# Adjacency mixer: reworked degree column sums, output staged in the residual buffer, shorter norm chains and a retuned last-layer/build interleave

A Trainium2 kernel in raw Bass, reviewed for correctness before it was run.

## The reference

~~~python
import numpy as np
import jax
import jax.numpy as jnp
def _softmax(x, axis=-1):
    return jax.nn.softmax(x, axis=axis)
def _gelu(x):
    return jax.nn.gelu(x, approximate=True)
def _silu(x):
    return jax.nn.silu(x)
def _sigmoid(x):
    return jax.nn.sigmoid(x)
def _layernorm(x, axis=-1, eps=1e-05):
    m = jnp.mean(x, axis=axis, keepdims=True)
    v = jnp.var(x, axis=axis, keepdims=True)
    return (x - m) / jnp.sqrt(v + eps)
def _scatter_add(tgt, idx, src, axis=0):
    return tgt.at[idx].add(src)
def _segment_sum(src, seg, n):
    return jax.ops.segment_sum(src, seg, n)
kernel_name = 'mk_adj_preln_d2_adj_r2_67130c'
def setup_inputs(seed: int=0):
    np.random.seed(seed)
    _w = jnp.asarray
    def _rec_inputs():
        import jax
        import jax.numpy as jnp
        _gk = jax.random.key(seed)
        x = -0.000929 + 1 * jax.random.normal(jax.random.fold_in(_gk, 1), (8, 2048, 64), jnp.float32)
        _a = jax.random.bernoulli(jax.random.fold_in(_gk, 2), 0.00195312, (8, 2048, 2048))
        _a = jnp.logical_or(_a, jnp.swapaxes(_a, -1, -2))
        _a = jnp.logical_or(_a, jnp.eye(2048, dtype=bool))
        _af = _a.astype(jnp.float32)
        _af = _af * jax.random.uniform(jax.random.fold_in(_gk, 3), (8, 2048, 2048), jnp.float32, 0.05, 1)
        adj = _af
        return (x, adj)
    x, adj = _rec_inputs()
    def _L0_gnn_setup():
        import jax, jax.numpy as jnp
        import numpy as np
        B, N, C, R = (4, 2048, 64, 16)
        EPS = 1e-12
        key = jax.random.key(seed)
        k_x, k_w, k_u = jax.random.split(key, 3)
        x = jax.random.normal(k_x, (B, N, C), dtype=jnp.float32)
        W = jax.random.uniform(k_w, (B, N, N), dtype=jnp.float32)
        U = 0.01 * jax.random.normal(k_u, (N, R), dtype=jnp.float32)
        w_scale = jnp.asarray(1.0, dtype=jnp.float32)
        return {'x': x, 'W': W, 'U': U, 'w_scale': w_scale}
    _L0_gnn_all = _L0_gnn_setup()
    _L0_gnn_in = {k: v for k, v in _L0_gnn_all.items() if k in ('U', 'w_scale')}
    del _L0_gnn_all
    def _L1_gnn_setup():
        import jax, jax.numpy as jnp
        import numpy as np
        B, N, D, L = (128, 325, 64, 3)
        EPS = 1e-05
        key = jax.random.key(seed)
        k = jax.random.split(key, 6)
        X = jax.random.normal(k[0], (B, N, D), dtype=jnp.float32)
        adj = jax.random.uniform(k[1], (B, N, N), dtype=jnp.float32)
        limit = float(np.sqrt(6.0 / (D + D)))
        W = jax.random.uniform(k[2], (L, D, D), minval=-limit, maxval=limit, dtype=jnp.float32)
        b = jnp.zeros((L, D), dtype=jnp.float32)
        gamma = jnp.ones((L, D), dtype=jnp.float32)
        beta = jnp.zeros((L, D), dtype=jnp.float32)
        return {'X': X, 'adj': adj, 'W': W, 'b': b, 'gamma': gamma, 'beta': beta}
    _L1_gnn_all = _L1_gnn_setup()
    _L1_gnn_in = {k: v for k, v in _L1_gnn_all.items() if k in ('W', 'b', 'gamma', 'beta')}
    del _L1_gnn_all
    return {'x': x, 'adj': adj, 'L0_gnn_U': _L0_gnn_in['U'], 'L0_gnn_w_scale': _L0_gnn_in['w_scale'], 'L1_gnn_W': _L1_gnn_in['W'], 'L1_gnn_b': _L1_gnn_in['b'], 'L1_gnn_gamma': _L1_gnn_in['gamma'], 'L1_gnn_beta': _L1_gnn_in['beta']}
def reference(x, adj, L0_gnn_U, L0_gnn_w_scale, L1_gnn_W, L1_gnn_b, L1_gnn_gamma, L1_gnn_beta):
    import jax
    import jax.numpy as jnp
    def _L0_gnn_ref(x, W, U, w_scale):
        import jax, jax.numpy as jnp
        import numpy as np
        B, N, C, R = (4, 2048, 64, 16)
        EPS = 1e-12
        Ws = 0.5 * (W + jnp.swapaxes(W, -1, -2))
        A = jax.nn.sigmoid(U @ U.T)
        K = Ws * A[None, :, :]
        deg = jnp.maximum(K.sum(axis=-1), EPS)
        d = jax.lax.rsqrt(deg)
        K = K * d[:, :, None] * d[:, None, :]
        return w_scale * jnp.einsum('bnm,bmc->bnc', K, x)
    def _L1_gnn_ref(X, adj, W, b, gamma, beta):
        import jax, jax.numpy as jnp
        import numpy as np
        B, N, D, L = (128, 325, 64, 3)
        EPS = 1e-05
        h = X
        for l in range(L):
            hw = jnp.einsum('bnd,de->bne', h, W[l])
            agg = jnp.einsum('bji,bjd->bid', adj, hw) + b[l]
            y = agg + h
            mu = jnp.mean(y, axis=-1, keepdims=True)
            var = jnp.mean(jnp.square(y - mu), axis=-1, keepdims=True)
            yn = (y - mu) * jax.lax.rsqrt(var + EPS) * gamma[l] + beta[l]
            h = jax.nn.relu(yn)
        return h
    h = jnp.maximum(_layernorm(x, axis=-1), 0.0)
    x = x + _L0_gnn_ref(h, adj, L0_gnn_U, L0_gnn_w_scale)
    h = jnp.maximum(_layernorm(x, axis=-1), 0.0)
    x = x + _L1_gnn_ref(h, adj, L1_gnn_W, L1_gnn_b, L1_gnn_gamma, L1_gnn_beta)
    return x
_drawn_inputs = setup_inputs
def setup_inputs(seed=0):
    import zlib
    import numpy as np
    out = dict(_drawn_inputs(seed))
    spreads = {'L1_gnn_b': (0.0, 0.1), 'L1_gnn_gamma': (1.0, 0.2), 'L1_gnn_beta': (0.0, 0.1)}
    factors = {'L0_gnn_U': 64.0}
    for name, (base, spread) in spreads.items():
        noise = np.random.default_rng([zlib.crc32(name.encode()), seed]).standard_normal(out[name].shape)
        drawn = base * np.exp(spread * noise) if base else spread * noise
        out[name] = jnp.asarray(drawn.astype(out[name].dtype))
    for name, factor in factors.items():
        out[name] = (out[name] * factor).astype(out[name].dtype)
    return out
~~~

## The kernel before

This version passed the check below.

~~~python
import concourse.bass as bass
from concourse import mybir
from contextlib import ExitStack
def adjacency_mixer_kernel(nc, x, adj, U, w_scale, W, bias, gamma, beta, out):
    fp32 = mybir.dt.float32
    bf16 = mybir.dt.bfloat16
    ALU = mybir.AluOpType
    ACT = mybir.ActivationFunctionType
    AX = mybir.AxisListType
    B, N, C = x.shape
    R = U.shape[1]
    L = W.shape[0]
    P = 128
    T = N // P
    CH = 512
    NC = N // CH
    TC = CH // P
    HT = T // 2
    HC = HT * C
    DEG_EPS = 1e-12
    LN_EPS = 1e-5
    BUILD = [(j, c) for j in range(T) for c in range(j // TC + 1)]
    NB = len(BUILD)
    AFFINE = 4
    OUTS = 2 + 2 * L
    def build_cols(j, c):
        return min((c + 1) * TC, j + 1) * P - c * CH
    def strip(j):
        return j * (j + 1) // 2 * P
    def flipped(i, c):
        return list(range(max(TC * c, i + 1), TC * (c + 1)))
    FLIPS = [[(half, i, 2 * half + odd) for half in range(2) for i in range(T) if flipped(i, 2 * half + odd)]
             for odd in range(2)]
    NF = [len(f) for f in FLIPS]
    NF0 = [sum(half == 0 for half, _, _ in f) for f in FLIPS]
    TURNS = [min(2 * T, max(8 + 2 * min(u, TC) + max(u - TC, 0), 0)) for u in range(NB + 1)]
    LAST_LEAVES = (TURNS.index(2 * T) + 3, TURNS.index(2 * T) + 8)
    LAST_NORMS = [u + 1 for u in LAST_LEAVES]
    RING = 4
    ctx = ExitStack()
    with ctx:
        def sb(name, shape, dt=fp32):
            return ctx.enter_context(nc.sbuf_tensor(name, shape, dt))
        def sem(name):
            return ctx.enter_context(nc.semaphore(name))
        Wt = sb("adjacency", [P, T, N])
        Kt = sb("k_lower", [P, strip(T)])
        ul = sb("u_left", [P, N], bf16)
        ur = sb("u_right", [P, N], bf16)
        xr = sb("x_residual", [P, T * C])
        hA = sb("h_a", [P, T * C])
        hB = sb("h_b", [P, T * C])
        G = sb("product_out", [P, CH])
        ident = sb("ident", [P, P])
        wl = sb("weights_twice", [P, L, 2 * C])
        bs = sb("bias_rows", [P, L, C])
        gs = sb("gamma_rows", [P, L, C])
        be = sb("beta_rows", [P, L, C])
        ws = sb("w_scale_col", [P, 1])
        ones = sb("ones", [P, 32])
        expo = sb("minus_half", [P, T])
        rows = sb("row_sums", [P, T, NC])
        deg = sb("degree", [P, T])
        dis = sb("degree_rsqrt", [P, T])
        dout = sb("degree_out", [P, T])
        rd = sb("norm_times_degree", [P, T])
        mean = sb("mean", [P, HT])
        var = sb("variance", [P, 2, HT])
        rstd = sb("rstd", [P, 2, HT])
        x_var = sb("x_variance", [P, T])
        x_rstd = sb("x_rstd", [P, T])
        KIND = 8
        cat = [Kt[:, m * T * P:(m + 1) * T * P].rearrange("p (t k) -> p t k", t=T) for m in range(2)]
        u_in = hA[:, 0:T * R].rearrange("p (t r) -> p t r", t=T)
        u_rest = [hA[:, (1 + m) * T * R:(2 + m) * T * R].rearrange("p (t r) -> p t r", t=T) for m in range(2)]
        u_part = [hB[:, m * T * R // 2:(m + 1) * T * R // 2].bitcast(bf16).rearrange("p (t r) -> p t r", t=T)
                  for m in range(3)]
        x_new = Kt[:, strip(T) - T * C:strip(T)]
        h1 = Kt[:, 0:T * C]
        turned_sb = hA[:, :].rearrange("p (s n) -> p s n", s=2)
        acc = ctx.enter_context(nc.psum_tensor("acc", [P, 2, CH], fp32))
        ring = ctx.enter_context(nc.psum_tensor("ring", [P, RING, CH], fp32))
        col = ctx.enter_context(nc.psum_tensor("column_sums", [P, CH], fp32))
        yps = ctx.enter_context(nc.psum_tensor("y_psum", [P, CH], fp32))
        w_in = [sem(f"strip_in_{j}") for j in range(T)]
        u_loaded = sem("u_loaded")
        const_in = sem("const_in")
        x_in = sem("x_in")
        xr_in = sem("xr_in")
        out_stored = sem("out_stored")
        wl_zeroed = sem("wl_zeroed")
        ident_made = sem("ident_made")
        ones_made = sem("ones_made")
        u_split = sem("u_split")
        u_turned = sem("u_turned")
        u_ready = sem("u_ready")
        gate_in = sem("gate_in")
        gated = sem("gated")
        turned_in = sem("turned_in")
        summed = sem("summed")
        k_made = sem("k_made")
        cols_summed = sem("cols_summed")
        cols_out = sem("cols_out")
        cols_turned = sem("cols_turned")
        deg_made = sem("deg_made")
        dis_made = sem("dis_made")
        dh_made = sem("dh_made")
        flip_in = [sem(f"flip_in_{side}") for side in ("even", "odd")]
        flip_out = [sem(f"flip_out_{side}") for side in ("even", "odd")]
        flip_used = [sem(f"flip_used_{side}") for side in ("even", "odd")]
        acc_done = sem("acc_done")
        g_out = sem("g_out")
        y_done = sem("y_done")
        x_centred = sem("x_centred")
        x_squared = sem("x_squared")
        x_var_made = sem("x_var_made")
        x_rstd_made = sem("x_rstd_made")
        x_moved = sem("x_moved")
        centred = sem("centred")
        squared = sem("squared")
        var_made = sem("var_made")
        rstd_made = sem("rstd_made")
        h_made = sem("h_made")
        strip_free = sem("strip_free")
        affine = sem("affine_step")
        affined = sem("affined")
        result = sem("result")
        step = sem("vector_step")
        def half(ap, p):
            return ap[:, p * HC:(p + 1) * HC]
        def tiles(ap):
            return ap.rearrange("p (t c) -> p t c", c=C)
        def over_c(ap):
            return ap.unsqueeze(2).broadcast_to([P, HT, C])
        def over_t(ap):
            return ap.unsqueeze(1).broadcast_to([P, HT, C])
        reads = [h1, hA[:, :], hB[:, :]]
        writes = [hA[:, :], hB[:, :], hA[:, :]]
        block = ctx.enter_context(nc.Block())
        @block.sync
        def _(sp):
            def load_x(b, dst, loaded):
                sp.dma_start(tiles(dst), x[b].rearrange("(t p) c -> p t c", p=P)).then_inc(loaded, 16)
            def load_strip(b, j):
                sp.dma_start(Wt[:, j, :], adj[b, j * P:(j + 1) * P, :]).then_inc(w_in[j], 16)
            sp.dma_start(u_in, U.rearrange("(t p) r -> p t r", p=P)).then_inc(u_loaded, 16)
            load_x(0, x_new, x_in)
            load_strip(0, 0)
            for q in range(2):
                sp.wait_ge(wl_zeroed, 1)
                sp.dma_start(wl[q * C:(q + 1) * C, :, q * C:(q + 1) * C], W.rearrange("l d e -> d l e")).then_inc(const_in, 16)
            for rows_sb, src in ((bs, bias), (gs, gamma), (be, beta)):
                sp.dma_start(rows_sb[:, :, :], src.partition_broadcast(P)).then_inc(const_in, 16)
            sp.dma_start(ws[:, :], w_scale.partition_broadcast(P)).then_inc(const_in, 16)
            load_x(0, xr[:, :], xr_in)
            for j in range(1, T):
                load_strip(0, j)
            def store(b):
                sp.wait_ge(result, 2 * b + 2)
                sp.dma_start(out[b].rearrange("(t p) c -> p t c", p=P), tiles(hA[:, :])).then_inc(out_stored, 16)
            with sp.Fori(0, B - 1) as b:
                sp.wait_ge(centred, OUTS * b + 2)
                load_x(b + 1, x_new, x_in)
                for j in range(T):
                    if j < T - 1:
                        sp.wait_ge(strip_free, (T - 1) * b + j + 1)
                    else:
                        sp.wait_ge(acc_done, OUTS * (b + 1))
                    load_strip(b + 1, j)
                store(b)
                sp.wait_ge(out_stored, 16 * (b + 1))
                load_x(b + 1, xr[:, :], xr_in)
            store(B - 1)
            sp.wait_ge(out_stored, 16 * B)
        @block.tensor
        def _(pe):
            def product(bank, h, j, c):
                o = C * (c % 2)
                return nc.tensor.matmul(acc[o:o + C, bank, :], h[:, j * C:(j + 1) * C],
                                        Wt[:, j, c * CH:(c + 1) * CH], start=(j == 0), stop=(j == T - 1))
            def layer_step(b, l, j, halves=(0, 1)):
                for p in halves:
                    if j == 0:
                        pe.wait_ge(g_out, OUTS * b + 2 * l + p + 1)
                    if j % HT == 0:
                        pe.wait_ge(h_made, 2 * L * b + 2 * l + j // HT + 1)
                    for c in (2 * p, 2 * p + 1):
                        m = product(p, reads[l], j, c)
                    if j == T - 1:
                        m.then_inc(acc_done, 1)
                return m
            def leave(b, n):
                pe.wait_ge(g_out, OUTS * b + n + 1)
                if n == 0:
                    pe.wait_ge(deg_made, b + 1)
                else:
                    pe.wait_ge(var_made, OUTS * b + n)
                rhs = ident[:, :] if n < 2 else wl[:, (n - 2) // 2, :]
                by_chunk = yps[:, :].rearrange("p (a k c) -> p a k c", a=2, c=C)
                for k in range(TC):
                    m = nc.tensor.matmul(by_chunk[:, :, k, :], G[:, k * P:(k + 1) * P], rhs, start=True, stop=True)
                m.then_inc(y_done, 1)
            def build_transposes(b, u):
                j, c = BUILD[u]
                if c == 0:
                    pe.wait_ge(w_in[j], 16 * (b + 1))
                if u == 0:
                    pe.wait_ge(x_var_made, 2 * b + 2)
                if u >= 2 or not isinstance(b, int):
                    pe.wait_ge(summed, NB * b + u - 1)
                for k in range(build_cols(j, c) // P):
                    m = nc.tensor.transpose(ring[:, 2 + u % 2, k * P:(k + 1) * P],
                                            Wt[:, c * TC + k, j * P:(j + 1) * P], ident[:, :])
                m.then_inc(turned_in, 1)
            def build_gate(b, u):
                j, c = BUILD[u]
                n = build_cols(j, c)
                if u >= 2 or not isinstance(b, int):
                    pe.wait_ge(k_made, NB * b + u - 1)
                nc.tensor.matmul(ring[:, u % 2, 0:n], ul[:, j * P:(j + 1) * P], ur[:, c * CH:c * CH + n],
                                 start=True, stop=True).then_inc(gate_in, 1)
            def column_sums(b, j):
                pe.wait_ge(k_made, NB * b + BUILD.index((j, j // TC)) + 1)
                for c in range((j - 1) // TC + 1):
                    n = min(CH, (j - c * TC) * P)
                    m = nc.tensor.matmul(col[32 * c:32 * c + 32, 0:n], ones[:, :],
                                         Kt[:, strip(j) + c * CH:strip(j) + c * CH + n],
                                         start=(j == c * TC + 1), stop=(j == T - 1), skip_group_check=True)
                if j == T - 1:
                    m.then_inc(cols_summed, 1)
            def column_sums_after(b, u):
                if u >= 0:
                    j, c = BUILD[u]
                    if 0 < j < T - 1 and c == j // TC:
                        column_sums(b, j)
            def build_tail(b):
                column_sums(b, T - 1)
                pe.wait_ge(cols_out, 2 * b + 2)
                if not isinstance(b, int):
                    pe.wait_ge(var_made, OUTS * b)
                by_chunk = yps[:, 0:T].rearrange("p (c k) -> p c k", k=TC)
                for k in range(TC):
                    n = NC if k < TC - 1 else NC - 1
                    m = nc.tensor.matmul(by_chunk[:, 0:n, k], G[0:32 * n, k * P:(k + 1) * P],
                                         ident[0:32 * n, 0:32 * (n - 1) + 1:32], start=True, stop=True)
                m.then_inc(cols_turned, 1)
            def flip(b, p, i):
                for odd in range(2):
                    c = 2 * p + odd
                    if (p, i, c) not in FLIPS[odd]:
                        continue
                    v = FLIPS[odd].index((p, i, c))
                    if v == 0:
                        pe.wait_ge(k_made, NB * (b + 1))
                    if v >= 2:
                        pe.wait_ge(flip_out[odd], NF[odd] * b + v - 1)
                    for k, j in enumerate(flipped(i, c)):
                        m = nc.tensor.transpose(ring[:, 2 * odd + v % 2, k * P:(k + 1) * P],
                                                Kt[:, strip(j) + i * P:strip(j) + (i + 1) * P], ident[:, :])
                    m.then_inc(flip_in[odd], 1)
            def k_product(b):
                flip(b, 0, 0)
                for p in range(2):
                    for i in range(T):
                        if p == 0 and i % HT == 0:
                            pe.wait_ge(dh_made, 2 * b + i // HT + 1)
                        if i + 1 < T:
                            flip(b, p, i + 1)
                        elif p == 0:
                            flip(b, 1, 0)
                        dh = hB[:, i * C:(i + 1) * C]
                        for odd in range(2):
                            c, o = 2 * p + odd, C * odd
                            if TC * c <= i:
                                n = min(CH, (i + 1) * P - c * CH)
                                m = nc.tensor.matmul(acc[o:o + C, p, 0:n], dh,
                                                     Kt[:, strip(i) + c * CH:strip(i) + c * CH + n],
                                                     start=(i == 0), stop=(i == T - 1), skip_group_check=True)
                        if i == T - 1:
                            m.then_inc(acc_done, 1)
                        for odd in range(2):
                            c, o = 2 * p + odd, C * odd
                            if (p, i, c) in FLIPS[odd]:
                                v = FLIPS[odd].index((p, i, c))
                                lo = flipped(i, c)[0] * P - c * CH
                                pe.wait_ge(flip_out[odd], NF[odd] * b + v + 1)
                                nc.tensor.matmul(acc[o:o + C, p, lo:CH], dh, turned_sb[:, odd, 0:CH - lo],
                                                 start=(i == 0 and c > 0), stop=False, skip_group_check=True)\
                                  .then_inc(flip_used[odd], 1)
                        if p == 1 and i == 2:
                            leave(b, 0)
            def full_layer(b, l):
                for p, steps in ((0, range(0, 8)), (1, range(0, 4)), (0, range(8, 16)), (1, range(4, 16))):
                    for j in steps:
                        layer_step(b, l, j, (p,))
                        if (p, j) == (0, 2):
                            leave(b, 2 * l + 1)
                        if (p, j) == (1, 6):
                            leave(b, 2 * l + 2)
            def last_layer_turn(b, k):
                j, p = k // 2, k % 2
                if j < 3:
                    j, p = k % 3, k // 3
                if k == 3:
                    leave(b, 2 * L - 1)
                m = layer_step(b, L - 1, j, (p,))
                if p == 1 and j < T - 1:
                    m.then_inc(strip_free, 1)
            def window(b):
                turn = 0
                for u in range(NB + 1):
                    turns = TURNS[u]
                    while turn < turns - 1:
                        last_layer_turn(b, turn)
                        turn += 1
                    if u < NB:
                        build_transposes(b + 1, u)
                    while turn < turns:
                        last_layer_turn(b, turn)
                        turn += 1
                    if u > 0:
                        build_gate(b + 1, u - 1)
                        column_sums_after(b + 1, u - 3)
                    for p in range(2):
                        if u == LAST_LEAVES[p]:
                            leave(b, 2 * L + p)
                column_sums_after(b + 1, NB - 2)
                build_tail(b + 1)
            pe.wait_ge(ident_made, 2)
            for m in range(2):
                pe.wait_ge(u_split, m + 1)
                for q in range(NC):
                    if m == 1:
                        pe.wait_ge(u_ready, q + 1)
                    for k in range(TC):
                        t = nc.tensor.transpose(ring[:, q, k * P:(k + 1) * P], cat[m][:, q * TC + k, :], ident[:, :])
                    t.then_inc(u_turned, 1)
            pe.wait_ge(u_ready, 2 * NC)
            pe.wait_ge(ones_made, 1)
            for u in range(NB + 1):
                if u < NB:
                    build_transposes(0, u)
                if u > 0:
                    build_gate(0, u - 1)
                    column_sums_after(0, u - 3)
            column_sums_after(0, NB - 2)
            build_tail(0)
            with pe.Fori(0, B - 1) as b:
                k_product(b)
                for l in range(L - 1):
                    full_layer(b, l)
                window(b)
            k_product(B - 1)
            for l in range(L - 1):
                full_layer(B - 1, l)
            for k in range(2 * T):
                last_layer_turn(B - 1, k)
            leave(B - 1, 2 * L)
            leave(B - 1, 2 * L + 1)
        @block.scalar
        def _(act):
            def gate(b, u):
                j, c = BUILD[u]
                n = build_cols(j, c)
                act.wait_ge(gate_in, NB * b + u + 1)
                nc.scalar.activation(ring[:, u % 2, 0:n], ring[:, u % 2, 0:n], ACT.Sigmoid).then_inc(gated, 1)
            def square(b, n, src):
                act.wait_ge(centred, OUTS * b + n + 1)
                if n > 0:
                    act.wait_ge(var_made, OUTS * b + n)
                nc.scalar.activation(yps[:, :], src, ACT.Square).then_inc(squared, 1)
            def square_x(b, p):
                act.wait_ge(x_centred, 2 * b + p + 1)
                nc.scalar.activation(ring[:, 2 + p, :], half(x_new, p), ACT.Square).then_inc(x_squared, 1)
            def move_x(b):
                act.wait_ge(x_centred, 2 * b + 2)
                if not isinstance(b, int):
                    act.wait_ge(centred, OUTS * b)
                for p in range(2):
                    nc.scalar.activation(half(hB, p), half(x_new, p), ACT.Relu).then_inc(x_moved, 1)
            def product_out(b, n):
                act.wait_ge(acc_done, OUTS * b + n + 1)
                if n == 0:
                    act.wait_ge(cols_turned, b + 1)
                else:
                    act.wait_ge(y_done, OUTS * b + n)
                nc.scalar.activation(G[:, :], acc[:, n % 2, :], ACT.Copy).then_inc(g_out, 1)
            def cols_to_sbuf(b):
                act.wait_ge(cols_summed, b + 1)
                if not isinstance(b, int):
                    act.wait_ge(y_done, OUTS * b)
                nc.scalar.activation(G[0:96, :], col[0:96, :], ACT.Copy).then_inc(cols_out, 1)
                nc.scalar.activation(G[96:128, 0:CH - P], col[96:128, 0:CH - P], ACT.Copy).then_inc(cols_out, 1)
            def flip_to_sbuf(b, v):
                _, i, c = FLIPS[0][v]
                n = len(flipped(i, c)) * P
                act.wait_ge(flip_in[0], NF[0] * b + v + 1)
                if v > 0:
                    act.wait_ge(flip_used[0], NF[0] * b + v)
                else:
                    act.wait_ge(xr_in, 16 * (b + 1))
                nc.scalar.activation(turned_sb[:, 0, 0:n], ring[:, v % 2, 0:n], ACT.Copy).then_inc(flip_out[0], 1)
            def k_and_layers(b):
                for v in range(NF[0]):
                    flip_to_sbuf(b, v)
                    if v == NF0[0]:
                        product_out(b, 0)
                    if v == NF0[0] + 6:
                        square(b, 0, half(h1, 0))
                product_out(b, 1)
                square(b, 1, half(h1, 1))
                for l in range(L - 1):
                    for p in range(2):
                        product_out(b, 2 + 2 * l + p)
                        square(b, 2 + 2 * l + p, half(writes[l], p))
                        if (l, p) == (0, 1) and not isinstance(b, int):
                            square_x(b + 1, 0)
                            square_x(b + 1, 1)
            def last_out(b, p):
                product_out(b, 2 * L + p)
                square(b, 2 * L + p, half(writes[L - 1], p))
            square_x(0, 0)
            square_x(0, 1)
            for u in range(NB):
                gate(0, u)
                if u == 4:
                    move_x(0)
            cols_to_sbuf(0)
            with act.Fori(0, B - 1) as b:
                k_and_layers(b)
                for u in range(NB):
                    gate(b + 1, u)
                    for p in range(2):
                        if u == LAST_LEAVES[p] - 2:
                            product_out(b, 2 * L + p)
                        if u == LAST_NORMS[p]:
                            square(b, 2 * L + p, half(writes[L - 1], p))
                    if u == LAST_NORMS[1] + 2:
                        move_x(b + 1)
                cols_to_sbuf(b + 1)
            k_and_layers(B - 1)
            last_out(B - 1, 0)
            last_out(B - 1, 1)
        @block.gpsimd
        def _(pool):
            pool.memset(wl[:, :, :], 0.0).then_inc(wl_zeroed, 1)
            pool.memset(ident[:, :], 0.0).then_inc(ident_made, 1)
            pool.wait_ge(ident_made, 1)
            pool.affine_select(out=ident[:, :], in_=ident[:, :], compare_op=ALU.not_equal, fill=1.0,
                               base=0, pattern=[[-1, P]], channel_multiplier=1).then_inc(ident_made, 1)
            pool.wait_ge(ones_made, 1)
            def root(b, n):
                pool.wait_ge(var_made, OUTS * b + n + 1)
                nc.gpsimd.tensor_tensor(rstd[:, n % 2, :], var[:, n % 2, :], expo[:, 0:HT], ALU.pow).then_inc(rstd_made, 1)
            def degree_root(b, p):
                pool.wait_ge(deg_made, b + 1)
                mine = slice(p * HT, (p + 1) * HT)
                nc.gpsimd.tensor_tensor(dis[:, mine], deg[:, mine], expo[:, 0:HT], ALU.pow).then_inc(dis_made, 1)
            def last_affine(b, p):
                dst = half(writes[L - 1], p)
                pool.wait_ge(rstd_made, OUTS * b + 1 + 2 * L + p)
                a = AFFINE * b + 2 * p
                nc.gpsimd.tensor_tensor(tiles(dst), tiles(dst), over_c(rstd[:, p, :]), ALU.mult).then_inc(affine, 1)
                pool.wait_ge(affine, a + 1)
                nc.gpsimd.tensor_tensor(tiles(dst), tiles(dst), over_t(gs[:, L - 1, :]), ALU.mult).then_inc(affine, 1)
                pool.wait_ge(affine, a + 2)
                nc.gpsimd.tensor_tensor(tiles(dst), tiles(dst), over_t(be[:, L - 1, :]), ALU.add).then_inc(affined, 1)
            def x_root(b):
                for p in range(2):
                    mine = slice(p * HT, (p + 1) * HT)
                    pool.wait_ge(x_var_made, 2 * b + p + 1)
                    nc.gpsimd.tensor_tensor(x_rstd[:, mine], x_var[:, mine], expo[:, 0:HT], ALU.pow)\
                      .then_inc(x_rstd_made, 1)
            def norm_roots(b):
                for p in range(2):
                    degree_root(b, p)
                for n in range(OUTS):
                    root(b, n)
                    if n == 3 and not isinstance(b, int):
                        x_root(b + 1)
                    if n >= 2 * L:
                        last_affine(b, n - 2 * L)
            x_root(0)
            with pool.Fori(0, B - 1) as b:
                norm_roots(b)
            norm_roots(B - 1)
        STEPS_BATCH = 3 * (OUTS + 2) + 5 + 2 * 2 + 2 * L * 5 - 2 * 3
        @block.vector
        def _(dve):
            steps = [0]
            steps_before = [0]
            def link(instruction):
                steps[0] += 1
                instruction.then_inc(step, 1)
                dve.wait_ge(step, steps[0] + steps_before[0])
            def add_transposed(b, u):
                j, c = BUILD[u]
                n = build_cols(j, c)
                at = strip(j) + c * CH
                dve.wait_ge(w_in[j], 16 * (b + 1))
                dve.wait_ge(turned_in, NB * b + u + 1)
                if (j, c) == (T - 1, NC // 2):
                    dve.wait_ge(x_moved, 2 * b + 2)
                nc.vector.tensor_tensor(Kt[:, at:at + n], Wt[:, j, c * CH:c * CH + n], ring[:, 2 + u % 2, 0:n],
                                        ALU.add).then_inc(summed, 1)
            def times_gate(b, u):
                j, c = BUILD[u]
                n = build_cols(j, c)
                at = strip(j) + c * CH
                dve.wait_ge(summed, NB * b + u + 1)
                dve.wait_ge(gated, NB * b + u + 1)
                nc.vector.scalar_tensor_tensor(out=Kt[:, at:at + n], in0=Kt[:, at:at + n], scalar=1.0,
                                               in1=ring[:, u % 2, 0:n], op0=ALU.mult, op1=ALU.mult,
                                               accum_out=rows[:, j, c:c + 1]).then_inc(k_made, 1)
            def centre(src, dst, done):
                link(nc.vector.tensor_reduce(mean[:, :], tiles(src), AX.X, ALU.add))
                link(nc.vector.tensor_scalar(mean[:, :], mean[:, :], 1.0 / C, None, ALU.mult))
                nc.vector.tensor_tensor(tiles(dst), tiles(src), over_c(mean[:, :]), ALU.subtract).then_inc(done, 1)
            def variance(b, n):
                dve.wait_ge(squared, OUTS * b + n + 1)
                link(nc.vector.tensor_reduce(var[:, n % 2, :], tiles(yps[:, :]), AX.X, ALU.add))
                nc.vector.tensor_scalar(var[:, n % 2, :], var[:, n % 2, :], 1.0 / C, LN_EPS, ALU.mult, ALU.add)\
                  .then_inc(var_made, 1)
            def x_norm(b):
                dve.wait_ge(x_in, 16 * (b + 1))
                for p in range(2):
                    if p > 0:
                        dve.wait_ge(x_centred, 2 * b + 1)
                    centre(half(x_new, p), half(x_new, p), x_centred)
                for p in range(2):
                    mine = slice(p * HT, (p + 1) * HT)
                    dve.wait_ge(x_squared, 2 * b + p + 1)
                    link(nc.vector.tensor_reduce(x_var[:, mine], tiles(ring[:, 2 + p, :]), AX.X, ALU.add))
                    nc.vector.tensor_scalar(x_var[:, mine], x_var[:, mine], 1.0 / C, LN_EPS, ALU.mult, ALU.add)\
                      .then_inc(x_var_made, 1)
            def degrees(b):
                dve.wait_ge(k_made, NB * (b + 1))
                link(nc.vector.tensor_reduce(deg[:, :], rows[:, :, :], AX.X, ALU.add))
                dve.wait_ge(cols_turned, b + 1)
                link(nc.vector.tensor_tensor(deg[:, 0:T - 1], deg[:, 0:T - 1], yps[:, 0:T - 1], ALU.add))
                nc.vector.tensor_scalar(deg[:, :], deg[:, :], 0.5, DEG_EPS, ALU.mult, ALU.max).then_inc(deg_made, 1)
                dve.wait_ge(x_rstd_made, 2 * b + 2)
                dve.wait_ge(x_moved, 2 * b + 2)
                for p in range(2):
                    dve.wait_ge(dis_made, 2 * b + p + 1)
                    mine = slice(p * HT, (p + 1) * HT)
                    link(nc.vector.tensor_tensor(rd[:, mine], dis[:, mine], x_rstd[:, mine], ALU.mult))
                    h = tiles(half(hB, p))
                    nc.vector.tensor_tensor(h, h, over_c(rd[:, mine]), ALU.mult).then_inc(dh_made, 1)
                link(nc.vector.tensor_scalar(dout[:, :], dis[:, :], ws[:, 0:1], 0.5, ALU.mult, ALU.mult))
            def flip_to_sbuf(b, v):
                _, i, c = FLIPS[1][v]
                n = len(flipped(i, c)) * P
                dve.wait_ge(flip_in[1], NF[1] * b + v + 1)
                if v > 0:
                    dve.wait_ge(flip_used[1], NF[1] * b + v)
                else:
                    dve.wait_ge(xr_in, 16 * (b + 1))
                nc.vector.tensor_copy(turned_sb[:, 1, 0:n], ring[:, 2 + v % 2, 0:n]).then_inc(flip_out[1], 1)
            def first_residual(b, p):
                dve.wait_ge(y_done, OUTS * b + p + 1)
                ys, xs, hs = tiles(yps[:, :]), half(xr, p), half(h1, p)
                link(nc.vector.tensor_tensor(ys, ys, over_c(dout[:, p * HT:(p + 1) * HT]), ALU.mult))
                dve.wait_ge(xr_in, 16 * (b + 1))
                link(nc.vector.tensor_tensor(xs, yps[:, :], xs, ALU.add))
                centre(xs, hs, centred)
            def first_relu(b, p):
                hs = half(h1, p)
                dve.wait_ge(rstd_made, OUTS * b + 1 + p)
                nc.vector.scalar_tensor_tensor(out=tiles(hs), in0=tiles(hs), scalar=0.0,
                                               in1=over_c(rstd[:, p, :]), op0=ALU.max, op1=ALU.mult).then_inc(h_made, 1)
            def layer_residual(b, l, p):
                src, dst = half(reads[l], p), half(writes[l], p)
                dve.wait_ge(y_done, OUTS * b + 3 + 2 * l + p)
                link(nc.vector.tensor_tensor(dst, yps[:, :], src, ALU.add))
                link(nc.vector.tensor_tensor(tiles(dst), tiles(dst), over_t(bs[:, l, :]), ALU.add))
                centre(dst, dst, centred)
            def layer_relu(b, l, p):
                dst = half(writes[l], p)
                dve.wait_ge(rstd_made, OUTS * b + 3 + 2 * l + p)
                link(nc.vector.tensor_tensor(tiles(dst), tiles(dst), over_c(rstd[:, p, :]), ALU.mult))
                link(nc.vector.tensor_tensor(tiles(dst), tiles(dst), over_t(gs[:, l, :]), ALU.mult))
                link(nc.vector.tensor_tensor(tiles(dst), tiles(dst), over_t(be[:, l, :]), ALU.add))
                nc.vector.tensor_scalar(dst, dst, 0.0, None, ALU.max).then_inc(h_made, 1)
            def last_relu(b, p):
                dst = half(writes[L - 1], p)
                dve.wait_ge(affined, 2 * b + p + 1)
                nc.vector.scalar_tensor_tensor(out=dst, in0=dst, scalar=0.0, in1=half(xr, p),
                                               op0=ALU.max, op1=ALU.add).then_inc(result, 1)
            def norms_to_layers(b):
                for v in range(NF[1]):
                    flip_to_sbuf(b, v)
                    if v == NF0[1] + 4:
                        first_residual(b, 0)
                    if v == NF0[1] + 6:
                        variance(b, 0)
                    if v == NF0[1] + 7:
                        first_relu(b, 0)
                first_residual(b, 1)
                variance(b, 1)
                first_relu(b, 1)
                for l in range(L - 1):
                    for p in range(2):
                        layer_residual(b, l, p)
                        variance(b, 2 + 2 * l + p)
                        layer_relu(b, l, p)
                        if (l, p) == (0, 1) and not isinstance(b, int):
                            x_norm(b + 1)
            dve.wait_ge(u_loaded, 16)
            parts_l = (0, 0, 1, 1, 0, 2, 1, 2)
            parts_r = (0, 1, 0, 1, 2, 0, 2, 1)
            nc.vector.memset(expo[:, :], -0.5)
            nc.vector.memset(rows[:, :, :], 0.0)
            nc.vector.memset(ones[:, :], 1.0).then_inc(ones_made, 1)
            rest = u_in
            for m in range(3):
                link(nc.vector.tensor_copy(u_part[m], rest))
                if m < 2:
                    link(nc.vector.tensor_tensor(u_rest[m], rest, u_part[m], ALU.subtract))
                    rest = u_rest[m]
            for side, parts in enumerate((parts_l, parts_r)):
                for q, m in enumerate(parts):
                    i = nc.vector.tensor_copy(cat[side][:, :, q * R:(q + 1) * R], u_part[m])
                i.then_inc(u_split, 1)
            for side, dst in enumerate((ul, ur)):
                for q in range(NC):
                    dve.wait_ge(u_turned, side * NC + q + 1)
                    nc.vector.tensor_copy(dst[:, q * CH:(q + 1) * CH], ring[:, q, :]).then_inc(u_ready, 1)
            dve.wait_ge(const_in, 16 * 6)
            x_norm(0)
            for u in range(NB + 1):
                if u < NB:
                    add_transposed(0, u)
                if u >= 1:
                    times_gate(0, u - 1)
            degrees(0)
            before = steps[0]
            with dve.Fori(0, B - 1) as b:
                steps_before[0] = STEPS_BATCH * b
                norms_to_layers(b)
                for u in range(NB + 1):
                    if u < NB:
                        add_transposed(b + 1, u)
                    if u >= 1:
                        times_gate(b + 1, u - 1)
                    for p in range(2):
                        if u == LAST_NORMS[p]:
                            layer_residual(b, L - 1, p)
                        if u == LAST_NORMS[p] + 2:
                            variance(b, 2 * L + p)
                        if u == NB - 4 + 2 * p:
                            last_relu(b, p)
                degrees(b + 1)
                assert steps[0] - before == STEPS_BATCH, (steps[0] - before)
            steps_before[0] = STEPS_BATCH * (B - 2)
            norms_to_layers(B - 1)
            for p in range(2):
                layer_residual(B - 1, L - 1, p)
                variance(B - 1, 2 * L + p)
                last_relu(B - 1, p)
_INS = ["x", "adj", "L0_gnn_U", "L0_gnn_w_scale", "L1_gnn_W", "L1_gnn_b", "L1_gnn_gamma", "L1_gnn_beta"]
def kernel(**inputs):
    import numpy as _np
    import concourse.bacc as _bacc
    from concourse import mybir as _mybir
    from concourse.bass_utils import run_bass_kernel_spmd as _run
    nc = _bacc.Bacc("TRN2", target_bir_lowering=False, num_devices=1, dynamic_dma_scratch_size=512)
    arrays, args = {}, []
    for name in _INS:
        a = _np.ascontiguousarray(inputs[name])
        if a.ndim == 0:
            a = a.reshape(1)
        arrays[f"in_{name}_dram"] = a
        args.append(nc.dram_tensor(f"in_{name}_dram", a.shape, _mybir.dt.from_np(a.dtype), kind="ExternalInput").ap())
    shape = inputs["x"].shape
    args.append(nc.dram_tensor("out_dram", shape, _mybir.dt.float32, kind="ExternalOutput").ap())
    adjacency_mixer_kernel(nc, *args)
    r = _run(nc, [arrays], core_ids=[0])
    return r.results[0]["out_dram"]
~~~

## The change

The change takes work off the critical tail of each batch. The last strip's column sums skip the trip through `col` and `G` and are added by narrow matmuls straight into the transposed sums in `yps`, so the evacuation can begin one strip earlier. The result is written into `xr` and stored from there, so `hA` is free for the next batch's flips without waiting for the store and reload. Centring loses one vector step, the gamma multiply moves ahead of the wait for `rstd`, two `leave` calls come one step earlier, and the last layer's turns are spread over more of the build window.

~~~diff
--- before.py
+++ after.py
@@ -32,9 +32,9 @@
     FLIPS = [[(half, i, 2 * half + odd) for half in range(2) for i in range(T) if flipped(i, 2 * half + odd)]
              for odd in range(2)]
     NF = [len(f) for f in FLIPS]
     NF0 = [sum(half == 0 for half, _, _ in f) for f in FLIPS]
-    TURNS = [min(2 * T, max(8 + 2 * min(u, TC) + max(u - TC, 0), 0)) for u in range(NB + 1)]
+    TURNS = [min(2 * T, 8 + 2 * min(u, TC) + int(0.8 * max(u - TC, 0))) for u in range(NB + 1)]
     LAST_LEAVES = (TURNS.index(2 * T) + 3, TURNS.index(2 * T) + 8)
     LAST_NORMS = [u + 1 for u in LAST_LEAVES]
     RING = 4
     ctx = ExitStack()
@@ -156,9 +156,9 @@
             for j in range(1, T):
                 load_strip(0, j)
             def store(b):
                 sp.wait_ge(result, 2 * b + 2)
-                sp.dma_start(out[b].rearrange("(t p) c -> p t c", p=P), tiles(hA[:, :])).then_inc(out_stored, 16)
+                sp.dma_start(out[b].rearrange("(t p) c -> p t c", p=P), tiles(xr[:, :])).then_inc(out_stored, 16)
             with sp.Fori(0, B - 1) as b:
                 sp.wait_ge(centred, OUTS * b + 2)
                 load_x(b + 1, x_new, x_in)
                 for j in range(T):
@@ -224,26 +224,31 @@
                 for c in range((j - 1) // TC + 1):
                     n = min(CH, (j - c * TC) * P)
                     m = nc.tensor.matmul(col[32 * c:32 * c + 32, 0:n], ones[:, :],
                                          Kt[:, strip(j) + c * CH:strip(j) + c * CH + n],
-                                         start=(j == c * TC + 1), stop=(j == T - 1), skip_group_check=True)
-                if j == T - 1:
+                                         start=(j == c * TC + 1), stop=(j == T - 2), skip_group_check=True)
+                if j == T - 2:
                     m.then_inc(cols_summed, 1)
             def column_sums_after(b, u):
                 if u >= 0:
                     j, c = BUILD[u]
                     if 0 < j < T - 1 and c == j // TC:
                         column_sums(b, j)
             def build_tail(b):
-                column_sums(b, T - 1)
                 pe.wait_ge(cols_out, 2 * b + 2)
                 if not isinstance(b, int):
                     pe.wait_ge(var_made, OUTS * b)
                 by_chunk = yps[:, 0:T].rearrange("p (c k) -> p c k", k=TC)
                 for k in range(TC):
-                    n = NC if k < TC - 1 else NC - 1
-                    m = nc.tensor.matmul(by_chunk[:, 0:n, k], G[0:32 * n, k * P:(k + 1) * P],
-                                         ident[0:32 * n, 0:32 * (n - 1) + 1:32], start=True, stop=True)
+                    n = NC if k < TC - 2 else NC - 1
+                    nc.tensor.matmul(by_chunk[:, 0:n, k], G[0:32 * n, k * P:(k + 1) * P],
+                                     ident[0:32 * n, 0:32 * (n - 1) + 1:32], start=True, stop=False,
+                                     skip_group_check=True)
+                for t in range(T - 1):
+                    if t % TC == 0:
+                        pe.wait_ge(k_made, NB * b + BUILD.index((T - 1, t // TC)) + 1)
+                    m = nc.tensor.matmul(yps[:, t:t + 1], Kt[:, strip(T - 1) + t * P:strip(T - 1) + (t + 1) * P],
+                                         ones[:, 0:1], start=(t == T - 2), stop=True, skip_group_check=True)
                 m.then_inc(cols_turned, 1)
             def flip(b, p, i):
                 for odd in range(2):
                     c = 2 * p + odd
@@ -292,11 +297,11 @@
             def full_layer(b, l):
                 for p, steps in ((0, range(0, 8)), (1, range(0, 4)), (0, range(8, 16)), (1, range(4, 16))):
                     for j in steps:
                         layer_step(b, l, j, (p,))
-                        if (p, j) == (0, 2):
+                        if (p, j) == (0, 1):
                             leave(b, 2 * l + 1)
-                        if (p, j) == (1, 6):
+                        if (p, j) == (1, 5):
                             leave(b, 2 * l + 2)
             def last_layer_turn(b, k):
                 j, p = k // 2, k % 2
                 if j < 3:
@@ -389,17 +394,17 @@
                 act.wait_ge(cols_summed, b + 1)
                 if not isinstance(b, int):
                     act.wait_ge(y_done, OUTS * b)
                 nc.scalar.activation(G[0:96, :], col[0:96, :], ACT.Copy).then_inc(cols_out, 1)
-                nc.scalar.activation(G[96:128, 0:CH - P], col[96:128, 0:CH - P], ACT.Copy).then_inc(cols_out, 1)
+                nc.scalar.activation(G[96:128, 0:CH - 2 * P], col[96:128, 0:CH - 2 * P], ACT.Copy).then_inc(cols_out, 1)
             def flip_to_sbuf(b, v):
                 _, i, c = FLIPS[0][v]
                 n = len(flipped(i, c)) * P
                 act.wait_ge(flip_in[0], NF[0] * b + v + 1)
                 if v > 0:
                     act.wait_ge(flip_used[0], NF[0] * b + v)
-                else:
-                    act.wait_ge(xr_in, 16 * (b + 1))
+                elif not isinstance(b, int):
+                    act.wait_ge(result, 2 * b)
                 nc.scalar.activation(turned_sb[:, 0, 0:n], ring[:, v % 2, 0:n], ACT.Copy).then_inc(flip_out[0], 1)
             def k_and_layers(b):
                 for v in range(NF[0]):
                     flip_to_sbuf(b, v)
@@ -483,9 +488,9 @@
             x_root(0)
             with pool.Fori(0, B - 1) as b:
                 norm_roots(b)
             norm_roots(B - 1)
-        STEPS_BATCH = 3 * (OUTS + 2) + 5 + 2 * 2 + 2 * L * 5 - 2 * 3
+        STEPS_BATCH = 53
         @block.vector
         def _(dve):
             steps = [0]
             steps_before = [0]
@@ -513,10 +518,10 @@
                                                in1=ring[:, u % 2, 0:n], op0=ALU.mult, op1=ALU.mult,
                                                accum_out=rows[:, j, c:c + 1]).then_inc(k_made, 1)
             def centre(src, dst, done):
                 link(nc.vector.tensor_reduce(mean[:, :], tiles(src), AX.X, ALU.add))
-                link(nc.vector.tensor_scalar(mean[:, :], mean[:, :], 1.0 / C, None, ALU.mult))
-                nc.vector.tensor_tensor(tiles(dst), tiles(src), over_c(mean[:, :]), ALU.subtract).then_inc(done, 1)
+                nc.vector.scalar_tensor_tensor(out=tiles(dst), in0=over_c(mean[:, :]), scalar=-1.0 / C, in1=tiles(src),
+                                               op0=ALU.mult, op1=ALU.add).then_inc(done, 1)
             def variance(b, n):
                 dve.wait_ge(squared, OUTS * b + n + 1)
                 link(nc.vector.tensor_reduce(var[:, n % 2, :], tiles(yps[:, :]), AX.X, ALU.add))
                 nc.vector.tensor_scalar(var[:, n % 2, :], var[:, n % 2, :], 1.0 / C, LN_EPS, ALU.mult, ALU.add)\
@@ -553,10 +558,10 @@
                 n = len(flipped(i, c)) * P
                 dve.wait_ge(flip_in[1], NF[1] * b + v + 1)
                 if v > 0:
                     dve.wait_ge(flip_used[1], NF[1] * b + v)
-                else:
-                    dve.wait_ge(xr_in, 16 * (b + 1))
+                elif not isinstance(b, int):
+                    dve.wait_ge(result, 2 * b)
                 nc.vector.tensor_copy(turned_sb[:, 1, 0:n], ring[:, 2 + v % 2, 0:n]).then_inc(flip_out[1], 1)
             def first_residual(b, p):
                 dve.wait_ge(y_done, OUTS * b + p + 1)
                 ys, xs, hs = tiles(yps[:, :]), half(xr, p), half(h1, p)
@@ -576,17 +581,17 @@
                 link(nc.vector.tensor_tensor(tiles(dst), tiles(dst), over_t(bs[:, l, :]), ALU.add))
                 centre(dst, dst, centred)
             def layer_relu(b, l, p):
                 dst = half(writes[l], p)
+                link(nc.vector.tensor_tensor(tiles(dst), tiles(dst), over_t(gs[:, l, :]), ALU.mult))
                 dve.wait_ge(rstd_made, OUTS * b + 3 + 2 * l + p)
                 link(nc.vector.tensor_tensor(tiles(dst), tiles(dst), over_c(rstd[:, p, :]), ALU.mult))
-                link(nc.vector.tensor_tensor(tiles(dst), tiles(dst), over_t(gs[:, l, :]), ALU.mult))
                 link(nc.vector.tensor_tensor(tiles(dst), tiles(dst), over_t(be[:, l, :]), ALU.add))
                 nc.vector.tensor_scalar(dst, dst, 0.0, None, ALU.max).then_inc(h_made, 1)
             def last_relu(b, p):
                 dst = half(writes[L - 1], p)
                 dve.wait_ge(affined, 2 * b + p + 1)
-                nc.vector.scalar_tensor_tensor(out=dst, in0=dst, scalar=0.0, in1=half(xr, p),
+                nc.vector.scalar_tensor_tensor(out=half(xr, p), in0=dst, scalar=0.0, in1=half(xr, p),
                                                op0=ALU.max, op1=ALU.add).then_inc(result, 1)
             def norms_to_layers(b):
                 for v in range(NF[1]):
                     flip_to_sbuf(b, v)
~~~

## The check

The check is the build for the chip, then a run in the instruction-level simulator with its race detector on. The run must end, and the outputs must be finite and agree with the reference within bounds. The ways it can end:

A. it passes
B. a data race: two accesses to the same memory (SBUF, PSUM or DRAM) that nothing orders, a PSUM bank conflict among them
C. a semaphore race: a wait that different increments can meet, or an increment or clear that is not ordered with a wait and can change what the wait sees
D. deadlock or hang: instructions wait on each other for ever, whether the build finds the cycle, the simulator stops, or the run times out
E. NaN or inf turns up in an output or on the way
F. wrong values: finite, but they differ from the reference by more than the check allows
G. a read of memory that was never written or still holds another tile's data, or an access out of bounds
H. the build refuses the kernel: no space, an operand or instruction that the hardware rules do not allow, or a check of the builder such as low-precision accumulation
I. the chip stops the program with an error

## The review, before the run

**Degree path (least trusted).** `cols_summed` now fires at `j == T - 2`. For j=14 the chunk c=3 has n=(14-12)*128=256, which matches the copy `G[96:128, 0:CH - 2 * P]`. In `build_tail`, k=0,1 use n=4 and read only `G` columns 0..255. k=2,3 use n=3 and read partitions 0..95, so no unwritten `G` is read. The four `k_made` waits (BUILD indices 36 to 39) cover chunks 0 to 3 of strip 15.

The accumulation flags are the problem. Each of the four k matmuls has `start=True` and writes columns {k, k+4, k+8, (k+12)} of the single bank `yps`, on all four quadrants. The Trainium skill, "PSUM — Partial Sum Buffer", says that a starting matmul clears the written bits of the whole 2 KiB bank on the quadrants it writes, not only those of its own columns. The data stays.

- k=0 sets the bits of 0, 4, 8, 12.
- k=1 clears them and sets 1, 5, 9, 13.
- k=2 clears those and sets 2, 6, 10.
- k=3 leaves only 3, 7, 11 set.

The t loop then runs with `start=(t == T - 2)`, so t=0..13 do not start. Only t=3, 7, 11 add. For t=0,1,2,4,5,6,8,9,10,12,13 the bit is clear, so strip 15's sum overwrites the sum of the earlier strips. t=14 has no earlier part and is right.

The old version also started four times, but nothing accumulated afterwards, so it was harmless. Other code leans on the bank-wide clear: `column_sums` starts at n=128 and lets later strips open new columns without a start.

Size: a row has about 8 off-diagonal neighbours plus the self loop. For tile 0 the sums from strips 1 to 14 vanish, roughly seven of eight neighbours, so `deg` shrinks several-fold and `dis` grows by about two. The self loop keeps `deg` positive, so the result is finite. Eleven of sixteen tiles are affected, and `dis` scales both sides of the product.

**`hA` and `xr`.** `last_relu` writes `xr`; SP stores after `result`, waits `out_stored`, then reloads. `first_residual` still waits `xr_in`. The peeled batch has an int `b`, so `elif not isinstance(b, int)` drops the `result` wait. The first flip still follows `k_made` >= NB*(b+1), whose last increment on the in-order vector engine comes at u=40, after `last_relu` at u=36 and 38. Ordered.

**Interleave.** `TURNS` reaches 32 at u=24, giving `LAST_LEAVES` (27, 32) and `LAST_NORMS` [28, 33]. Before build u, at least TURNS[u]-1 turns are issued. The strip needs are met: j=7 at u=10 has 20 against 16, j=9 at u=15 has 24 against 20, j=12 at u=24 has 31 against 26. `product_out` falls at u=25, 30, `square` at 28, 33, `variance` at 30, 35, and `move_x` at 35, before `add_transposed` 38 needs it. No cycle.

**Moved `leave` calls.** (0,1) follows the needed `g_out` chain, and (1,5) still comes after (0,15) in the step order. `yps` reuse stays behind `var_made`.

**Step count.** Links per batch: centre 10, variance 8, x variance 2, first residual 4, layer residual 12, layer relu 12, degrees 5. That totals 53, as `STEPS_BATCH = 53` states.

**Gamma before rstd.** `variance` has already waited on `squared`, so the scalar engine has finished reading `dst`, and its wait on `centred` orders the write before the read. The algebra is unchanged.

**Centre.** `mean` now holds the sum and the factor is -1/C. The broadcast `in0` has the same shape as `in1`. Each later rewrite of `mean` follows a wait that depends on `centred` or `x_centred`.

**PSUM ownership.** `cols_out`, `cols_turned` and `deg_made` order `col`, `G` and `yps` across engines. The fault breaks no ordering, so a race detector would not see it.

A 7%, B 3%, C 1%, D 2%, E 1%, F 83%, G 1%, H 2%, I 0%.

Forecast: F

## The result

The version gave wrong values.

~~~text
output 0 (8, 2048, 64): relative error 2.922e-01 (under 2e-2 is asked for); farthest at (2, 184, 59): 14.357585906982422 for 2.041565418243408
~~~

## The repair

A later version passed the same check. Against the failing version:

~~~diff
--- before.py
+++ after.py
@@ -241,13 +241,13 @@
                 for k in range(TC):
                     n = NC if k < TC - 2 else NC - 1
                     nc.tensor.matmul(by_chunk[:, 0:n, k], G[0:32 * n, k * P:(k + 1) * P],
-                                     ident[0:32 * n, 0:32 * (n - 1) + 1:32], start=True, stop=False,
+                                     ident[0:32 * n, 0:32 * (n - 1) + 1:32], start=(k == 0), stop=False,
                                      skip_group_check=True)
                 for t in range(T - 1):
                     if t % TC == 0:
                         pe.wait_ge(k_made, NB * b + BUILD.index((T - 1, t // TC)) + 1)
                     m = nc.tensor.matmul(yps[:, t:t + 1], Kt[:, strip(T - 1) + t * P:strip(T - 1) + (t + 1) * P],
-                                         ones[:, 0:1], start=(t == T - 2), stop=True, skip_group_check=True)
+                                         ones[:, 0:1], start=False, stop=(t == T - 2), skip_group_check=True)
                 m.then_inc(cols_turned, 1)
             def flip(b, p, i):
                 for odd in range(2):
~~~

## Which parts matter

Each of these was run through the same check:

- only the part of the repair at lines 244 to 244 (from `ident[0:32 * n, 0:32 * (n - 1) + 1:32], start=True, stop=False,`) of the failing version: passed the check
- only the part of the repair at lines 250 to 250 (from `ones[:, 0:1], start=(t == T - 2), stop=True, skip_group_check=True)`) of the failing version: gave wrong values, as before

## Why

**Fault.** The cause is `start=True` on the four `k` matmuls in `build_tail`:

`ident[0:32 * n, 0:32 * (n - 1) + 1:32], start=True, stop=False,`

These matmuls share the bank `yps` and each writes all 128 partitions. The Trainium skill, "PSUM — Partial Sum Buffer", states that a starting matmul clears the written bits of the whole 2 KiB bank on the quadrants it writes. It leaves the data and then sets the bits of its own columns. Later matmuls without a start add where a bit is set and overwrite where it is clear.

T is 16 and TC is 4, so the column is `c * 4 + k`:

- k=0 writes columns 0, 4, 8, 12 and sets their bits.
- k=1 clears those and sets 1, 5, 9, 13.
- k=2 clears those and sets 2, 6, 10.
- k=3 clears those and leaves only 3, 7, 11 set.

All fourteen earlier sums, columns 0 to 13, are in the bank at this point; column 14 has no earlier part.

The `t` loop then issues strip 15's sums with `start=(t == T - 2)`, so t=0 to 13 do not start. Columns 3, 7 and 11 add. Columns 0, 1, 2, 4, 5, 6, 8, 9, 10, 12 and 13 find a clear bit, and strip 15's sum replaces the earlier strips' sums.

`degrees` adds `yps[:, 0:T - 1]` to `deg`, so in eleven of sixteen tiles each row that had a nonzero earlier sum gets a degree that is too small. Its power of minus one half, `dis`, is then too large, and it scales both the input and the output of the first product. The self loop keeps `deg` positive, so the values stay finite.

The tool reports "relative error 2.922e-01 (under 2e-2 is asked for)". The farthest element lies in row 184. That row is in tile 1, one of the overwritten columns, and its value is too large (14.36 for 2.04).

**Repair.** `start=(k == 0)` is the cure. k=0 clears the bank's written bits once. k=1, 2 and 3 write columns whose bits are clear, so they overwrite and set them. All earlier sums then carry a set bit when the `t` loop runs, and strip 15 adds to them. The run with this line alone passed.

The other edit, `start=False, stop=(t == T - 2)`, is not needed. Alone it gave wrong values as before, because the `k` matmuls still clear each other's bits. In the failing version the start at t=14 comes last and column 14 holds nothing to keep. It clears the bits only after every addition is done. Without a start, column 14's bit is clear from k=0 on, so it overwrites either way.

The cure changes the arithmetic and does not merely quiet a check.

**The rest of the change.** The other parts (the store from `xr`, `TURNS`, the moved `leave` calls, the shorter `centre`, the gamma order) are untouched by the repair and pass with it.

**Not settled.** No run shows `deg` or the written bits themselves, and the value 14.36 was not derived. Nothing shows what the check would have said without the newly added `skip_group_check=True` (not run).

## On a chip

It would do harm on a chip: the degrees, and so the outputs, would be wrong with no error raised. This rests on the PSUM skill page, which gives the bank-wide clear of written bits as measured on trn2 and says that such a kernel gets wrong numbers that only a comparison with a reference catches.

## The review in hindsight

The review was right in letter and in cause. The deciding step was to follow the written bits of `yps` one matmul at a time, ending at "k=3 leaves only 3, 7, 11 set", and then to ask which of those bits the non-starting `t` matmuls would meet. It also asked why the older version could start four times unharmed: "nothing accumulated afterwards". That places the fault in the meeting of an old habit and a new accumulation.

It judged the start at t=14 correctly too: "t=14 has no earlier part and is right." The run of line 250 alone, which still failed, and the run of line 244 alone, which passed, agree with this: the start at t=14 is neither the cause nor in the way of the cure.

Its support from `column_sums` was sound. That routine starts at `j == c * TC + 1` with 128 columns and lets later strips open further columns without a start, which works only if the first start cleared the written bits of the whole bank on the quadrant it writes.

The size estimate was rough, but nothing in the forecast depended on its exact value.

## What to carry to other kernels

When a change makes matmuls accumulate onto a PSUM bank that several earlier matmuls filled, list the written bits after each of those matmuls. Each start clears the bits of the whole bank on the quadrants it writes, so on those quadrants only the columns written by the last starter, or after it, can still be added to. Put the start only on the first matmul into each quadrant of the bank that is used, and let the others open their disjoint columns by overwriting where the bit is clear. A later start in other columns of the same bank and quadrants leaves a sum's data in place, but a matmul without a start that should add to that sum afterwards overwrites it.
